# A change to a kernel

A Trainium2 kernel in Tile for eight cores. Each change is traced through the code before it is run; then its result is given, and at the end why.

## The reference

~~~python
import numpy as np
import jax
import jax.numpy as jnp
def _softmax(x, axis=-1):
    return jax.nn.softmax(x, axis=axis)
def _gelu(x):
    return jax.nn.gelu(x, approximate=True)
def _silu(x):
    return jax.nn.silu(x)
def _sigmoid(x):
    return jax.nn.sigmoid(x)
def _layernorm(x, axis=-1, eps=1e-05):
    m = jnp.mean(x, axis=axis, keepdims=True)
    v = jnp.var(x, axis=axis, keepdims=True)
    return (x - m) / jnp.sqrt(v + eps)
def _scatter_add(tgt, idx, src, axis=0):
    return tgt.at[idx].add(src)
def _segment_sum(src, seg, n):
    return jax.ops.segment_sum(src, seg, n)
kernel_name = 'mk_adaln_d1_jaxref_r4_0a29e5'
def setup_float32(seed: int=0):
    np.random.seed(seed)
    _w = jnp.asarray
    def _L0_attn_setup():
        import jax, jax.numpy as jnp
        import numpy as np
        B, C, L = (64, 128, 1024)
        key = jax.random.key(0)
        x = jax.random.normal(key, (B, C, L), dtype=jnp.float32)
        return {'x': x}
    _L0_attn_in = _L0_attn_setup()
    def _L0_ffn_setup():
        import jax, jax.numpy as jnp
        import numpy as np
        D_MODEL = 1024
        D_FF = 2752
        key = jax.random.key(0)
        k1, k2, k3, k4 = jax.random.split(key, 4)
        x = jax.random.normal(k1, (2, 512, D_MODEL), dtype=jnp.float32)
        W_gate = jax.random.normal(k2, (D_FF, D_MODEL), dtype=jnp.float32) * D_MODEL ** (-0.5)
        W_up = jax.random.normal(k3, (D_FF, D_MODEL), dtype=jnp.float32) * D_MODEL ** (-0.5)
        W_down = jax.random.normal(k4, (D_MODEL, D_FF), dtype=jnp.float32) * D_FF ** (-0.5)
        return {'x': x, 'W_gate': W_gate, 'W_up': W_up, 'W_down': W_down}
    _L0_ffn_in = _L0_ffn_setup()
    _L0_c = _w((lambda *s: np.random.randn(*s).astype(np.float32) * 0.05)(2, 1024))
    _L0_wmod = _w((lambda *s: np.random.randn(*s).astype(np.float32) * 0.05)(1024, 6 * 1024) * 1024 ** (-0.5))
    _d = {'L0_attn_x': _L0_attn_in['x'], 'L0_ffn_W_gate': _L0_ffn_in['W_gate'], 'L0_ffn_W_up': _L0_ffn_in['W_up'], 'L0_ffn_W_down': _L0_ffn_in['W_down'], 'L0_c': _L0_c, 'L0_wmod': _L0_wmod}
    _x0 = _d['L0_attn_x']
    _d['L0_attn_x'] = jax.random.normal(jax.random.fold_in(jax.random.key(0), 1), (2, 2048, 1024), dtype=_x0.dtype)
    del _x0
    return _d
def reference_float32(L0_attn_x, L0_ffn_W_gate, L0_ffn_W_up, L0_ffn_W_down, L0_c, L0_wmod):
    def _L0_attn_ref(x):
        import jax, jax.numpy as jnp
        import numpy as np
        B, C, L = (64, 128, 1024)
        b, c, l = x.shape
        q = jnp.transpose(x, (2, 0, 1))
        scale = jnp.asarray(c, x.dtype) ** 0.5
        scores = jnp.einsum('lnc,lmc->lnm', q, q) / scale
        prob = jax.nn.softmax(scores, axis=-1)
        msg = jnp.einsum('lnm,lmc->lnc', prob, q)
        return x + jnp.transpose(msg, (1, 2, 0))
    def _L0_ffn_ref(x, W_gate, W_up, W_down):
        import jax, jax.numpy as jnp
        import numpy as np
        D_MODEL = 1024
        D_FF = 2752
        out_shape = x.shape[:-1] + (W_down.shape[0],)
        xf = x.reshape(-1, x.shape[-1])
        up = jnp.einsum('td,fd->tf', xf, W_up)
        gate = jax.nn.silu(jnp.einsum('td,fd->tf', xf, W_gate))
        h = gate * up
        y = jnp.einsum('tf,df->td', h, W_down)
        return y.reshape(out_shape)
    x = L0_attn_x
    mod = (_silu(L0_c) @ L0_wmod).reshape(L0_c.shape[0], 6, 1, -1)
    sa, ca, ga, sb, cb, gb = (mod[:, 0], mod[:, 1], mod[:, 2], mod[:, 3], mod[:, 4], mod[:, 5])
    ga = (2 * (ga >= 0) - 1) * jnp.maximum(jnp.abs(ga), 0.25)
    gb = (2 * (gb >= 0) - 1) * jnp.maximum(jnp.abs(gb), 0.25)
    h = _layernorm(x, axis=-1) * (1 + ca) + sa
    x = x + ga * _L0_attn_ref(h)
    h = _layernorm(x, axis=-1) * (1 + cb) + sb
    x = x + gb * _L0_ffn_ref(h, L0_ffn_W_gate, L0_ffn_W_up, L0_ffn_W_down)
    return x
_drawn_inputs = setup_float32
def setup_float32(seed=0):
    import zlib
    import numpy as np
    out = dict(_drawn_inputs(seed))
    spreads = {}
    factors = {}
    for name, (base, spread) in spreads.items():
        noise = np.random.default_rng([zlib.crc32(name.encode()), seed]).standard_normal(out[name].shape)
        drawn = base * np.exp(spread * noise) if base else spread * noise
        out[name] = jnp.asarray(drawn.astype(out[name].dtype))
    for name, factor in factors.items():
        out[name] = (out[name] * factor).astype(out[name].dtype)
    return out
def setup_inputs():
    return {k: jnp.asarray(v).astype(jnp.bfloat16) for k, v in setup_float32(0).items()}
def reference(**inputs):
    out = reference_float32(**{k: v.astype(jnp.float32) for k, v in inputs.items()})
    return jax.tree.map(lambda v: v.astype(jnp.bfloat16), out)
~~~

## The kernel

This version passes the check below. Lines that stand in the diff are not repeated here, as marked.

~~~python
import numpy as np
import concourse.bass as bass
import concourse.tile as tile
from concourse import mybir
from concourse.masks import make_identity
ALL = ("core_a", "core_b", "hbm")
BF = mybir.dt.bfloat16
F32 = mybir.dt.float32
ACTF = mybir.ActivationFunctionType
ALU = mybir.AluOpType
GROUPS = [list(range(8))]
NB = 8
NJ = 21
LEFT = 64
CHUNKS = [[0, 1, 2, 3, 4], [5, 6, 7, 8, 9], [10, 11, 12, 13, 14], [15, 16, 17, 18, 19, 20, 21]]
WDCH = [list(range(0, 11)), list(range(11, 22))]
def input_shard_spec():
    return {
        "L0_attn_x": (None, ALL, None),
# ... lines 20 to 26 stand in the diff
    x_d = ins["L0_attn_x"]
    wg_d = ins["L0_ffn_W_gate"]
    wu_d = ins["L0_ffn_W_up"]
    wd_d = ins["L0_ffn_W_down"]
# ... lines 31 to 38 stand in the diff
    with big as big, per as per, wrk as wrk, tc.tile_pool(name="drp", bufs=1, space=bass.MemoryType.DRAM) as drp:
        A0 = 0
# ... lines 41 to 118 stand in the diff
            qaa = tl(big, [128, 2, 1024], BF, "qaa", offset=C0)
            qab = tl(big, [128, 2, 1024], BF, "qab", offset=C0 + 4096)
            qbb = tl(big, [128, 2, 1024], BF, "qbb", offset=C0 + 8192)
# ... lines 122 to 151 stand in the diff
                for j in CHUNKS[i]:
                    for w_sb in (wg_sb, wu_sb):
                        if j < NJ:
                            blocks.append((off, 128, w_sb[:, j * 128:(j + 1) * 128], ident[:]))
                            off += 128
                        else:
                            blocks.append((off, LEFT, w_sb[0:LEFT, NJ * 128:NJ * 128 + 128], ident[0:LEFT, 0:LEFT]))
# ... lines 159 to 165 stand in the diff
                    e = grp[-1][0] + grp[-1][1]
                    evac(stage[i][:, o0:e], pt[:, 0:e - o0])
            def transpose_wd(i):
# ... lines 169 to 175 stand in the diff
                            nc.tensor.transpose(pt[:, k, :], src, ident[:])
                        else:
                            nc.tensor.transpose(pt[0:LEFT, k, :], wd_sb[:, NJ * 128:2752], ident[:])
                    full = [j for j in grp if j < NJ]
                    evac(stage_d[i][:, g:g + len(full), :], pt[:, 0:len(full), :])
                    if len(full) < len(grp):
# ... lines 182 to 191 stand in the diff
                with tc.collective(replica_groups=GROUPS, shared_outs=[wgu[i][:] for i in idx], sems=len(idx), stream="w") as cc:
                    incs = []
                    for s, i in zip(cc.sems, idx):
# ... lines 195 to 275 stand in the diff
            T1 = tl(per, [128, 3, 8], F32, "T1")
            nc.vector.tensor_tensor(S3[:], Q[:, 0:3, :], K1[:], op=ALU.mult)
            nc.vector.tensor_tensor(S3[:], S3[:], K4[:], op=ALU.add)
            for q, K in ((3, K2), (4, K3)):
                nc.vector.tensor_tensor(T1[:], K[:], Q[:, q:q + 1, :].to_broadcast([128, 3, 8]), op=ALU.mult)
                nc.vector.tensor_tensor(S3[:], S3[:], T1[:], op=ALU.add)
            M = tl(per, [128, 2, 8], F32, "M")
            E = tl(per, [128, 2, 2, 8], F32, "E")
            nc.vector.tensor_tensor(M[:], S3[:, 0:2, :], S3[:, 1:3, :], op=ALU.max)
            nc.vector.tensor_tensor(E[:, 0], S3[:, 0:2, :], M[:], op=ALU.subtract)
            nc.vector.tensor_tensor(E[:, 1], S3[:, 1:3, :], M[:], op=ALU.subtract)
            nc.scalar.activation(E[:], E[:], ACTF.Exp, scale=float(2048.0 ** -0.5))
            nc.vector.tensor_tensor(M[:], E[:, 0], E[:, 1], op=ALU.add)
            nc.vector.reciprocal(M[:], M[:])
            nc.vector.tensor_tensor(M[:], M[:], g1[:], op=ALU.mult)
            kap = tl(per, [128, 2, 8], F32, "kap")
# ... lines 292 to 315 stand in the diff
                nc.vector.tensor_tensor(w[:], x1T[:, blk, :], mean[:], op=ALU.subtract)
# ... lines 317 to 325 stand in the diff
                for i, ch in enumerate(CHUNKS):
                    if j in ch:
                        return wgu[i], (j - ch[0]) * 256
            j = 0
            first = 3
            groups = [list(range(first))] + [[j] for j in range(first, NJ)]
            for grp in groups:
                pg = {}
                for j in grp:
                    pg[j] = (tl(ps, [128, 512], F32, "pg", tag="mm", bufs=6), tl(ps, [128, 512], F32, "pu", tag="mm", bufs=6))
                for r in range(NB):
                    for j in grp:
                        wt, o = wcol(j)
                        nc.tensor.matmul(pg[j][0][:], wt[:, r, o:o + 128], h2[:, r, :], start=(r == 0), stop=(r == 7))
                        nc.tensor.matmul(pg[j][1][:], wt[:, r, o + 128:o + 256], h2[:, r, :], start=(r == 0), stop=(r == 7))
                for j in grp:
                    sg = tl(wrk, [128, 512], BF, "sg", tag="t512", bufs=5)
                    nc.scalar.activation(sg[:], pg[j][0][:], ACTF.Silu)
                    nc.vector.tensor_tensor(actv[:, j, :], pg[j][1][:], sg[:], op=ALU.mult)
            wt, o = wcol(21)
            pl = tl(ps, [128, 512], F32, "pl", tag="mm", bufs=6)
            for r in range(NB):
                nc.tensor.matmul(pl[:], wt[:, r, o:o + 128], h2[:, r, :], start=(r == 0), stop=(r == 7))
            sg = tl(wrk, [128, 512], BF, "sg", tag="t512", bufs=5)
            up = tl(wrk, [64, 512], BF, "up", tag="up", bufs=1)
            nc.scalar.activation(sg[0:64, :], pl[0:64, :], ACTF.Silu)
            nc.scalar.copy(up[:], pl[64:128, :])
            nc.vector.tensor_tensor(actv[0:64, 21, :], up[:], sg[0:64, :], op=ALU.mult)
            wd = [tl(big, [128, 8, 11, 128], BF, f"wd{i}", offset=A0 + 22528 * i) for i in range(2)]
            with tc.collective(replica_groups=GROUPS, shared_outs=[wd[0][:], wd[1][:]], sems=2, stream="w") as cc:
                incs = []
                for i in range(2):
                    incs.append(cc.remote_dma_broadcast_einops(
                        wd[i][:].rearrange("p r a b -> p r (a b)"), stage_d[i][:].rearrange("p a b -> p (a b)"),
                        remote_sem=cc.sems[i], repeat="R p f -> S p R f"))
                for i in range(2):
                    cc.wait_inc(cc.sems[i], incs[i], acquire=[wd[i][:]])
            x1k = tl(big, [128, 4, 1024], BF, "x1k", offset=D0)
            for t in range(4):
                pt = tl(ps, [128, 1024], BF, "ptx", tag="tr", bufs=2)
# ... lines 366 to 376 stand in the diff
            nc.vector.tensor_copy(g2r[:], pgt[:])
            gbd = drp.tile([2, 1024], F32, name="gbd")
            nc.sync.dma_start(gbd[:].rearrange("b (k p) -> (b k) p", p=128), g2r[:])
            for b in range(2):
                nc.sync.dma_start(gb[:, b, :], gbd[b:b + 1, :].to_broadcast([128, 1024]))
            for t in range(4):
                b = t // 2
                ob = tl(wrk, [128, 1024], BF, "ob", tag="ob", bufs=2)
                for h in range(2):
                    po = tl(ps, [128, 512], F32, "po", tag="mm", bufs=6)
                    for j in range(22):
                        kk = 128 if j < NJ else LEFT
                        nc.tensor.matmul(po[:], actv[0:kk, j, t * 128:(t + 1) * 128],
                                         wd[j // 11][0:kk, 4 * h:4 * h + 4, j % 11, :], start=(j == 0), stop=(j == 21))
                    tmp = tl(wrk, [128, 512], BF, "tmp", tag="t512", bufs=5)
                    nc.vector.tensor_tensor(tmp[:], po[:], gb[:, b, 512 * h:512 * (h + 1)], op=ALU.mult)
                    nc.vector.tensor_tensor(ob[:, 512 * h:512 * (h + 1)], tmp[:], x1k[:, t, 512 * h:512 * (h + 1)], op=ALU.add)
                rec = tl(big, [128, 8, 1024], BF, f"rec{t}", offset=B0 + 16384 * (t % 2))
                with tc.collective(replica_groups=GROUPS, shared_outs=[rec[:]], sems=1, stream="o") as cc:
                    inc = cc.remote_dma_broadcast_einops(rec[:], ob[:], remote_sem=cc.sems[0], repeat="R p f -> S p R f")
                    cc.wait_inc(cc.sems[0], inc, acquire=[rec[:]])
                nc.sync.dma_start(
                    out[b].rearrange("(r t p) d -> t p r d", r=8, t=2)[t % 2], rec[:])
~~~

## The check

Each version is built for the chip and then run in the instruction-level simulator with its race detector on. The run must end, and the outputs must be finite and agree with the reference within bounds. A version can fail by a data race, a semaphore race, a deadlock, NaN or inf, wrong values, a read of memory that it has not written, or a refusal by the build. The simulator fills memory that was never written with NaN and refuses most reads of bytes that still belong to an earlier tile. Tile gives a tile its slot at its first write; tiles of one tag take their slots in the order in which the code first writes them, while other ready work may be reordered; a deadlock over slots is found when the kernel is built.

## Change 1, to the kernel above

~~~diff
--- before.py
+++ after.py
@@ -20,7 +20,6 @@
         "L0_ffn_W_gate": (None, ALL),
         "L0_ffn_W_up": (None, ALL),
         "L0_ffn_W_down": (ALL, None),
-        "L0_wmod": (None, ALL),
     }
 def kernel(tc, ins, outs):
     nc = tc.nc
@@ -31,8 +30,8 @@
     c_d = ins["L0_c"]
     wm_d = ins["L0_wmod"]
     out = outs[0]
-    sel_d = nc.inline_tensor(np.tile(np.eye(5, dtype=np.float32), (8, 1)), name="sel_tab")
-    id16_d = nc.inline_tensor(np.kron(np.eye(8), np.tile(np.eye(2), (2, 1))).astype(np.float32), name="id16_tab")
+    sel_d = nc.inline_tensor(np.tile(np.eye(4, dtype=np.float32), (8, 1)), name="sel_tab")
+    hl_d = nc.inline_tensor(np.kron(np.eye(8), np.tile(np.eye(2), (2, 1))).astype(np.float32), name="hl_tab")
     big = tc.tile_pool(name="big", bufs=1)
     per = tc.tile_pool(name="per", bufs=1)
     wrk = tc.tile_pool(name="wrk", bufs=3)
@@ -41,78 +40,92 @@
         B0 = 45056
         C0 = B0 + 47104
         D0 = C0 + 22528
+        E0 = D0 + 11264
         def tl(pool, shape, dt, name, **k):
             return pool.tile(shape, dt, name=name, **k)
         ch_cols = [sum(256 if j < NJ else 128 for j in ch) for ch in CHUNKS]
         ch_off = [A0, A0 + 20480, B0, B0 + 20480]
+        nc.scalar.preload_act_table_set("natural_log_exp_and_others")
         c_sb = tl(per, [16, 128], BF, "c_sb")
         nc.scalar.dma_start(c_sb[:], c_d[:, :].rearrange("b (k p) -> (b k) p", p=128))
+        sel = tl(per, [32, 4], F32, "sel")
+        hl = tl(per, [32, 16], F32, "hl")
+        nc.scalar.dma_start(sel[:], sel_d[:, :])
+        nc.scalar.dma_start(hl[:], hl_d[:, :])
+        pid = nc.sync.partition_id()
         xs = tl(big, [128, 4, 1024], BF, "xs", offset=B0)
-        for b in range(2):
-            for t in range(2):
-                nc.sync.dma_start(xs[:, b * 2 + t, :], x_d[b, t * 128:(t + 1) * 128, :])
-        wm = tl(big, [128, 8, 768], BF, "wm", offset=B0 + 8192)
-        for h in range(2):
-            nc.scalar.dma_start(
-                wm[:, 4 * h:4 * h + 4, :],
-                wm_d[512 * h:512 * (h + 1), :].rearrange("(k p) c -> p k c", p=128))
-        sel = tl(per, [40, 5], F32, "sel")
-        id16 = tl(per, [32, 16], F32, "id16")
-        nc.scalar.dma_start(sel[:], sel_d[:, :])
-        nc.scalar.dma_start(id16[:], id16_d[:, :])
-        ident = tl(per, [128, 128], BF, "ident")
-        make_identity(nc, ident[:])
-        oh = tl(per, [128, 5, 5], BF, "oh")
-        nc.vector.memset(oh[:], 0.0)
-        for q in range(5):
-            nc.vector.memset(oh[:, q, q:q + 1], 1.0)
-        ones = tl(per, [128, 128], BF, "ones")
-        nc.vector.memset(ones[:], 1.0 / 1024.0)
+        xorder = [0, 2, 1, 3]
+        for i in xorder:
+            nc.sync.dma_start(xs[:, i, :], x_d[i // 2, (i % 2) * 128:(i % 2 + 1) * 128, :])
+        wm = [tl(big, [128, 8, 384], BF, f"wm{h}", offset=B0 + 8192 + 6144 * h) for h in range(2)]
+        def load_wm(h):
+            for u in range(2):
+                nc.sync.dma_start(
+                    wm[h][:, 4 * u:4 * u + 4, :],
+                    wm_d[512 * u:512 * (u + 1), bass.ds(pid * 384 + 3072 * h, 384)].rearrange("(k p) c -> p k c", p=128))
         wg_sb = tl(big, [128, NJ * 128 + 128], BF, "wg_sb", offset=D0)
         wu_sb = tl(big, [128, NJ * 128 + 128], BF, "wu_sb", offset=D0 + 5632)
         wd_sb = tl(per, [128, 2752], BF, "wd_sb")
+        def load_gu(j0, j1):
+            for w_sb, w_d in ((wg_sb, wg_d), (wu_sb, wu_d)):
+                v = w_d[0:NJ * 128, :].rearrange("(p j) d -> p j d", j=NJ)
+                nc.sync.dma_start(w_sb[:, j0 * 128:j1 * 128].rearrange("p (j d) -> p j d", d=128), v[:, j0:j1, :])
+        load_wm(0)
+        load_gu(0, 5)
+        load_wm(1)
+        load_gu(5, NJ)
         for w_sb, w_d in ((wg_sb, wg_d), (wu_sb, wu_d)):
-            nc.sync.dma_start(
-                w_sb[:, 0:NJ * 128],
-                w_d[0:NJ * 128, :].rearrange("(p j) d -> p (j d)", j=NJ))
             nc.sync.dma_start(w_sb[0:LEFT, NJ * 128:NJ * 128 + 128], w_d[NJ * 128:2752, :])
         nc.sync.dma_start(wd_sb[:], wd_d[:, :])
+        ident = tl(per, [128, 128], BF, "ident")
+        make_identity(nc, ident[:])
+        oh = tl(per, [128, 32], BF, "oh")
+        nc.vector.memset(oh[:], 0.0)
+        nc.vector.memset(oh[:, 0:1], 1.0)
+        ones = tl(per, [128, 128], BF, "ones")
+        nc.vector.memset(ones[:], 1.0 / 1024.0)
+        epst = tl(per, [128, 1], F32, "epst")
+        nc.vector.memset(epst[:], 1e-5)
+        stage = [tl(per, [128, ch_cols[i]], BF, f"stage{i}") for i in range(4)]
+        stage_d = [tl(per, [128, 11, 128], BF, f"stage_d{i}") for i in range(2)]
         psA = tc.tile_pool(name="psA", bufs=1, space=bass.MemoryType.PSUM)
         with psA as ps:
-            th = tl(per, [16, 128], F32, "th")
-            nc.scalar.activation(th[:], c_sb[:], ACTF.Exp, scale=-1.0)
+            def trt(shape, dt, name):
+                return tl(ps, shape, dt, name, tag="tr", bufs=2)
+            def rowt(name):
+                return tl(ps, [128, 512], F32, name, tag="row", bufs=2)
+            ps_c = trt([128, 16], BF, "ps_c")
+            nc.tensor.transpose(ps_c[:], c_sb[:], ident[0:16, 0:16])
+            cT = tl(per, [128, 16], F32, "cT")
+            th = tl(per, [128, 16], F32, "th")
+            scT = tl(per, [128, 2, 16], BF, "scT")
+            nc.vector.tensor_copy(cT[:], ps_c[:])
+            nc.scalar.activation(th[:], cT[:], ACTF.Exp, scale=-1.0)
             nc.vector.tensor_scalar(th[:], th[:], 1.0, None, op0=ALU.add)
             nc.vector.reciprocal(th[:], th[:])
-            nc.vector.tensor_tensor(th[:], th[:], c_sb[:], op=ALU.mult)
-            sc = tl(per, [16, 2, 128], BF, "sc")
-            nc.vector.tensor_copy(sc[:, 0, :], th[:])
-            nc.vector.tensor_tensor(sc[:, 1, :], th[:], sc[:, 0, :], op=ALU.subtract)
-            ps_sc = tl(ps, [128, 2, 16], BF, "ps_sc", tag="tr", bufs=2)
-            for u in range(2):
-                nc.tensor.transpose(ps_sc[:, u, :], sc[:, u, :], ident[0:16, 0:16])
-            scT = tl(per, [128, 4, 8], BF, "scT")
-            nc.vector.tensor_copy(scT[:].rearrange("p b k -> p (b k)"), ps_sc[:].rearrange("p b k -> p (b k)"))
-            ps_mod = tl(ps, [4, 1024], F32, "ps_mod", tag="row", bufs=1)
-            for k in range(8):
-                nc.tensor.matmul(ps_mod[:, 0:512], scT[:, :, k], wm[:, k, 0:512], start=(k == 0), stop=(k == 7))
-                nc.tensor.matmul(ps_mod[:, 512:768], scT[:, :, k], wm[:, k, 512:768], start=(k == 0), stop=(k == 7))
-            modrow = tl(per, [4, 768], F32, "modrow")
-            nc.scalar.copy(modrow[:], ps_mod[:, 0:768])
-            modG = tl(per, [32, 768], F32, "modG")
-            with tc.collective(replica_groups=GROUPS, shared_outs=[modG[:]], sems=1, stream="mod") as cc:
-                inc = cc.remote_dma_broadcast_einops(modG[:], modrow[:], remote_sem=cc.sems[0], repeat="R b f -> S (R b) f")
-                cc.wait_inc(cc.sems[0], inc, acquire=[modG[:]])
+            nc.vector.tensor_tensor(th[:], th[:], cT[:], op=ALU.mult)
+            nc.vector.tensor_copy(scT[:, 0, :], th[:])
+            nc.vector.tensor_tensor(scT[:, 1, :], th[:], scT[:, 0, :], op=ALU.subtract)
+            scv = scT[:].rearrange("p u (b k) -> p (u b) k", k=8)
             z = tl(big, [128, 4, 1024], BF, "z", offset=B0 + 20480)
-            epst = tl(per, [128, 1], F32, "epst")
-            nc.vector.memset(epst[:], 1e-5)
             mv = tl(per, [128, 4, 2], F32, "mv")
             rs = tl(per, [128, 4], F32, "rs")
-            for i in range(4):
-                st = tl(wrk, [128, 2, 6], F32, "st", tag="st")
-                for h in range(2):
-                    nc.vector.bn_stats(st[:, h, :], xs[:, i, 512 * h:512 * (h + 1)])
-                nc.vector.bn_aggr(mv[:, i, :], st[:].rearrange("p a b -> p (a b)"))
-                nc.scalar.activation(rs[:, i:i + 1], mv[:, i, 1:2], ACTF.Ln, bias=epst[:])
+            junk = tl(big, [128, 1024], BF, "junk", offset=C0 + 20480)
+            nm = tl(per, [128, 2], F32, "nm")
+            for n, i in enumerate(xorder):
+                if n == 2:
+                    nc.scalar.activation(junk[:], xs[:, i, :], ACTF.Copy, accum_out=nm[:, 0:1])
+                    nc.vector.tensor_scalar(mv[:, i, 0:1], nm[:, 0:1], 1.0 / 1024.0, None, op0=ALU.mult)
+                    nc.vector.tensor_scalar(nm[:, 1:2], nm[:, 0:1], -1.0 / 1024.0, None, op0=ALU.mult)
+                    nc.scalar.activation(junk[:], xs[:, i, :], ACTF.Square, bias=nm[:, 1:2], accum_out=mv[:, i, 1:2])
+                    sc = 1.0 / 1024.0
+                else:
+                    st = tl(wrk, [128, 2, 6], F32, "st", tag="st")
+                    for h in range(2):
+                        nc.vector.bn_stats(st[:, h, :], xs[:, i, 512 * h:512 * (h + 1)])
+                    nc.vector.bn_aggr(mv[:, i, :], st[:].rearrange("p a b -> p (a b)"))
+                    sc = 1.0
+                nc.scalar.activation(rs[:, i:i + 1], mv[:, i, 1:2], ACTF.Ln, bias=epst[:], scale=sc)
                 nc.scalar.activation(rs[:, i:i + 1], rs[:, i:i + 1], ACTF.Exp, scale=-0.5)
                 nc.vector.tensor_scalar(z[:, i, :], xs[:, i, :], mv[:, i, 0:1], rs[:, i:i + 1],
                                         op0=ALU.subtract, op1=ALU.mult)
@@ -122,30 +135,123 @@
             for t in range(2):
                 nc.scalar.activation(qaa[:, t, :], z[:, t, :], ACTF.Square)
                 nc.vector.tensor_tensor(qab[:, t, :], z[:, t, :], z[:, 2 + t, :], op=ALU.mult)
-                nc.scalar.activation(qbb[:, t, :], z[:, 2 + t, :], ACTF.Square)
-            ps_st = tl(ps, [5, 1024], F32, "ps_st", tag="row", bufs=1)
-            for h in range(2):
-                n = 0
-                for t in range(2):
-                    for q, src in ((3, z[:, t, :]), (0, qaa[:, t, :]), (4, z[:, 2 + t, :]), (1, qab[:, t, :]), (2, qbb[:, t, :])):
-                        nc.tensor.matmul(ps_st[:, 512 * h:512 * (h + 1)], oh[:, q, :], src[:, 512 * h:512 * (h + 1)],
-                                         start=(n == 0), stop=(n == 9))
-                        n += 1
-            strow = tl(per, [5, 1024], F32, "strow")
-            nc.scalar.copy(strow[:], ps_st[:])
-            stG = tl(per, [40, 1024], F32, "stG")
+                if t == 0:
+                    nc.scalar.activation(qbb[:, t, :], z[:, 2 + t, :], ACTF.Square)
+                else:
+                    nc.vector.tensor_tensor(qbb[:, t, :], z[:, 2 + t, :], z[:, 2 + t, :], op=ALU.mult)
+            SA, CA, GA = range(3)
+            def mod_rows(h):
+                pm = rowt(f"pm{h}")
+                for k in range(8):
+                    nc.tensor.matmul(pm[0:4, 0:384], scv[:, :, k], wm[h][:, k, :], start=(k == 0), stop=(k == 7))
+                row = tl(per, [4, 384], F32, f"modrow{h}")
+                nc.scalar.copy(row[:], pm[0:4, 0:384])
+                G = tl(per, [32, 384], F32, f"modG{h}")
+                with tc.collective(replica_groups=GROUPS, shared_outs=[G[:]], sems=1, stream=f"mod{h}") as cc:
+                    inc = cc.remote_dma_broadcast_einops(G[:], row[:], remote_sem=cc.sems[0], repeat="R b f -> S (R b) f")
+                    cc.wait_inc(cc.sems[0], inc, acquire=[G[:]])
+                return G
+            def mod_cols(h, G):
+                pc = trt([128, 3, 16], F32, f"pc{h}")
+                for j in range(3):
+                    nc.tensor.matmul(pc[:, j, :], G[:, j * 128:(j + 1) * 128], hl[:], start=True, stop=True)
+                m = tl(per, [128, 2, 3, 8], F32, f"mod{h}")
+                for b in range(2):
+                    nc.vector.tensor_copy(
+                        m[:, b].rearrange("p c k -> p (c k)").rearrange("p (r j) -> p r j", j=3),
+                        pc[:].rearrange("p j (r b) -> p b r j", b=2)[:, b])
+                return m
+            G0 = mod_rows(0)
+            sp = [rowt("sp0"), rowt("sp1"), trt([128, 512], F32, "sp2")]
+            for t in range(2):
+                for g, src in ((3, z[:, t, :]), (4, z[:, 2 + t, :]), (1, qab[:, t, :]), (0, qaa[:, t, :]), (2, qbb[:, t, :])):
+                    for h in range(2):
+                        dst = sp[h][32 * g:32 * g + 32, :] if g < 4 else sp[2][32 * h:32 * h + 32, :]
+                        nc.tensor.matmul(dst, oh[:], src[:, 512 * h:512 * (h + 1)], start=(t == 0), stop=(t == 1),
+                                         tile_position=(0, 32 * (g if g < 4 else h)))
+            strow = tl(big, [128, 1536], F32, "strow", offset=B0 + 36864)
+            nc.gpsimd.memset(strow[64:128, 1024:1536], 0.0)
+            nc.scalar.copy(strow[:, 0:512], sp[0][:])
+            nc.vector.tensor_copy(strow[:, 512:1024], sp[1][:])
+            nc.scalar.copy(strow[0:64, 1024:1536], sp[2][0:64, :])
+            stG = tl(big, [32, 1536], F32, "stG", offset=E0)
             with tc.collective(replica_groups=GROUPS, shared_outs=[stG[:]], sems=1, stream="stat") as cc:
-                inc = cc.remote_dma_broadcast_einops(stG[:], strow[:], remote_sem=cc.sems[0], repeat="R q f -> S (R q) f")
+                inc = cc.remote_dma_broadcast_einops(stG[:], strow[0:128:32, :], remote_sem=cc.sems[0], repeat="R q f -> S (R q) f")
                 cc.wait_inc(cc.sems[0], inc, acquire=[stG[:]])
-            stage = [tl(per, [128, ch_cols[i]], BF, f"stage{i}") for i in range(4)]
-            stage_d = [tl(per, [128, 11, 128], BF, f"stage_d{i}") for i in range(2)]
+            mod = mod_cols(0, G0)
+            def clamp(dst, src, shape):
+                m = tl(wrk, shape, F32, "cl_m", tag="cl_m")
+                s = tl(wrk, shape, F32, "cl_s", tag="cl_s")
+                nc.vector.scalar_tensor_tensor(m[:], src, -1.0, src, op0=ALU.mult, op1=ALU.max)
+                nc.vector.tensor_scalar(m[:], m[:], 0.25, None, op0=ALU.max)
+                nc.vector.tensor_scalar(s[:], src, 0.0, 2.0, op0=ALU.is_ge, op1=ALU.mult)
+                nc.vector.scalar_tensor_tensor(dst, s[:], -1.0, m[:], op0=ALU.add, op1=ALU.mult)
+            A1 = tl(per, [128, 2, 8], F32, "A1")
+            nc.vector.tensor_scalar(A1[:], mod[:, :, CA, :], 1.0, None, op0=ALU.add)
+            hT = tl(big, [128, NB, 512], BF, "hT", offset=B0 + 28672)
+            Dt = tl(big, [128, NB, 256], BF, "Dt", offset=C0 + 12288)
+            for blk in range(0, NB, 2):
+                pt = trt([128, 2, 512], BF, "ptz")
+                for u in range(2):
+                    for i in range(4):
+                        nc.tensor.transpose(pt[:, u, i * 128:(i + 1) * 128], z[:, i, (blk + u) * 128:(blk + u + 1) * 128], ident[:])
+                for u in range(2):
+                    k = blk + u
+                    nc.scalar.activation(hT[:, k, 0:256], pt[:, u, 0:256], ACTF.Identity,
+                                         bias=mod[:, 0, SA, k:k + 1], scale=A1[:, 0, k:k + 1])
+                    nc.vector.tensor_scalar(hT[:, k, 256:512], pt[:, u, 256:512], A1[:, 1, k:k + 1], mod[:, 1, SA, k:k + 1],
+                                            op0=ALU.mult, op1=ALU.add)
+                    nc.gpsimd.tensor_tensor(Dt[:, k, :], hT[:, k, 256:512], hT[:, k, 0:256], op=ALU.subtract)
+            g1 = tl(per, [128, 2, 8], F32, "g1")
+            clamp(g1[:], mod[:, :, GA, :], [128, 2, 8])
+            gg = tl(per, [128, 2, 8], F32, "gg")
+            nc.vector.tensor_scalar(gg[:], g1[:], 2.0, None, op0=ALU.mult)
+            dg = tl(big, [128, 2, NB, 128], BF, "dg", offset=B0 + 43008)
+            for k in range(NB):
+                for b in range(2):
+                    nc.vector.tensor_scalar(dg[:, b, k, :], ident[:], gg[:, b, k:k + 1], None, op0=ALU.mult)
+            K1 = tl(per, [128, 3, 8], F32, "K1")
+            K2 = tl(per, [128, 3, 8], F32, "K2")
+            K3 = tl(per, [128, 3, 8], F32, "K3")
+            K4 = tl(per, [128, 3, 8], F32, "K4")
+            Aa, Ab, sa_, sb_ = A1[:, 0, :], A1[:, 1, :], mod[:, 0, SA, :], mod[:, 1, SA, :]
+            nc.gpsimd.memset(K2[:, 2, :], 0.0)
+            nc.gpsimd.memset(K3[:, 0, :], 0.0)
+            V = nc.vector
+            V.tensor_tensor(K1[:, 0, :], Aa, Aa, op=ALU.mult)
+            V.tensor_tensor(K1[:, 1, :], Aa, Ab, op=ALU.mult)
+            V.tensor_tensor(K1[:, 2, :], Ab, Ab, op=ALU.mult)
+            V.scalar_tensor_tensor(K2[:, 0, :], Aa, 2.0, sa_, op0=ALU.mult, op1=ALU.mult)
+            V.tensor_tensor(K2[:, 1, :], Aa, sb_, op=ALU.mult)
+            V.tensor_tensor(K3[:, 1, :], Ab, sa_, op=ALU.mult)
+            V.scalar_tensor_tensor(K3[:, 2, :], Ab, 2.0, sb_, op0=ALU.mult, op1=ALU.mult)
+            V.scalar_tensor_tensor(K4[:, 0, :], sa_, 2048.0, sa_, op0=ALU.mult, op1=ALU.mult)
+            V.scalar_tensor_tensor(K4[:, 1, :], sa_, 2048.0, sb_, op0=ALU.mult, op1=ALU.mult)
+            V.scalar_tensor_tensor(K4[:, 2, :], sb_, 2048.0, sb_, op0=ALU.mult, op1=ALU.mult)
+            NP = 4
+            base = tl(big, [128, NB - NP, 512], BF, "base", offset=C0 + 16384)
+            xb = []
+            def base_block(k, last):
+                p = tl(ps, [128, 512], F32, f"xb{k}", tag="xb", bufs=NP)
+                for i in range(4):
+                    nc.tensor.matmul(p[:, i * 128:(i + 1) * 128], xs[:, i, k * 128:(k + 1) * 128], ident[:], start=True, stop=False,
+                                     skip_group_check=True)
+                for b in range(2):
+                    nc.tensor.matmul(p[:, 256 * b:256 * (b + 1)], dg[:, b, k, :], hT[:, k, 256 * b:256 * (b + 1)], start=False, stop=last,
+                                     skip_group_check=True)
+                return p
+            for k in range(NP, NB):
+                p = base_block(k, True)
+                nc.scalar.copy(base[:, k - NP, :], p[:])
+            for k in range(NP):
+                xb.append(base_block(k, False))
             nev = [0]
             def evac(dst, src):
                 nev[0] += 1
                 if nev[0] % 2:
+                    nc.scalar.copy(dst, src)
+                else:
                     nc.vector.tensor_copy(dst, src)
-                else:
-                    nc.scalar.copy(dst, src)
             def transpose_chunk(i):
                 blocks = []
                 off = 0
@@ -159,7 +265,7 @@
                             off += LEFT
                 while blocks:
                     grp, blocks = blocks[:7], blocks[7:]
-                    pt = tl(ps, [128, 1024], BF, "pt", tag="tr", bufs=2)
+                    pt = trt([128, 1024], BF, "ptw")
                     o0 = grp[0][0]
                     for (o, n, src, idn) in grp:
                         nc.tensor.transpose(pt[:, o - o0:o - o0 + n], src, idn)
@@ -169,7 +275,7 @@
                 js = WDCH[i]
                 for g in range(0, 11, 6):
                     grp = js[g:g + 6]
-                    pt = tl(ps, [128, 8, 128], BF, "pt", tag="tr", bufs=2)
+                    pt = trt([128, 8, 128], BF, "ptd")
                     for k, j in enumerate(grp):
                         if j < NJ:
                             src = wd_sb[:, 0:NJ * 128].rearrange("p (q j) -> p j q", j=NJ)[:, j, :]
@@ -182,10 +288,6 @@
                         nc.vector.memset(stage_d[i][:, g + len(full), :], 0.0)
                         nc.vector.tensor_copy(stage_d[i][0:LEFT, g + len(full), :], pt[0:LEFT, len(full), :])
             wgu = [None] * 4
-            for i in range(4):
-                transpose_chunk(i)
-            for i in range(2):
-                transpose_wd(i)
             def send_chunks(idx):
                 for i in idx:
                     wgu[i] = tl(big, [128, 8, ch_cols[i]], BF, f"wgu{i}", offset=ch_off[i])
@@ -195,81 +297,15 @@
                         incs.append(cc.remote_dma_broadcast_einops(wgu[i][:], stage[i][:], remote_sem=s, repeat="R p f -> S p R f"))
                     for s, i, inc in zip(cc.sems, idx, incs):
                         cc.wait_inc(s, inc, acquire=[wgu[i][:]])
+            transpose_chunk(0)
+            transpose_chunk(1)
             send_chunks([0, 1])
-            xT = tl(big, [128, NB, 512], BF, "xT", offset=B0 + 28672)
-            zT = tl(big, [128, NB, 512], BF, "zT", offset=B0 + 36864)
-            for (dst, src) in ((xT, xs), (zT, z)):
-                for blk in range(0, NB, 2):
-                    pt = tl(ps, [128, 2, 512], BF, "pt2", tag="tr", bufs=2)
-                    for u in range(2):
-                        for i in range(4):
-                            nc.tensor.transpose(pt[:, u, i * 128:(i + 1) * 128], src[:, i, (blk + u) * 128:(blk + u + 1) * 128], ident[:])
-                    evac(dst[:, blk:blk + 2, :], pt[:])
-            ps_mc = tl(ps, [128, 6, 16], F32, "ps_mc", tag="col", bufs=1)
-            for j in range(6):
-                nc.tensor.matmul(ps_mc[:, j, :], modG[:, j * 128:(j + 1) * 128], id16[:], start=True, stop=True)
-            mod = tl(per, [128, 2, 6, 8], F32, "mod")
-            for b in range(2):
-                nc.vector.tensor_copy(
-                    mod[:, b].rearrange("p c k -> p (c k)").rearrange("p (r j) -> p r j", j=6),
-                    ps_mc[:].rearrange("p j (r b) -> p b r j", b=2)[:, b])
-            SA, CA, GA, SB, CB, GB = range(6)
-            def clamp(dst, src, shape):
-                m = tl(wrk, shape, F32, "cl_m", tag="cl_m")
-                s = tl(wrk, shape, F32, "cl_s", tag="cl_s")
-                nc.vector.scalar_tensor_tensor(m[:], src, -1.0, src, op0=ALU.mult, op1=ALU.max)
-                nc.vector.tensor_scalar(m[:], m[:], 0.25, None, op0=ALU.max)
-                nc.vector.tensor_scalar(s[:], src, 0.0, 2.0, op0=ALU.is_ge, op1=ALU.mult)
-                nc.vector.scalar_tensor_tensor(dst, s[:], -1.0, m[:], op0=ALU.add, op1=ALU.mult)
-            A1 = tl(per, [128, 2, 8], F32, "A1")
-            nc.vector.tensor_scalar(A1[:], mod[:, :, CA, :], 1.0, None, op0=ALU.add)
-            A2 = tl(per, [128, 2, 8], F32, "A2")
-            nc.vector.tensor_scalar(A2[:], mod[:, :, CB, :], 1.0, None, op0=ALU.add)
-            g1 = tl(per, [128, 2, 8], F32, "g1")
-            clamp(g1[:], mod[:, :, GA, :], [128, 2, 8])
-            S1 = mod[:, :, SA, :]
-            al = tl(per, [128, 2, 8], F32, "al")
-            ga2 = tl(per, [128, 2, 8], F32, "ga2")
-            nc.vector.scalar_tensor_tensor(al[:], g1[:], 2.0, A1[:], op0=ALU.mult, op1=ALU.mult)
-            nc.vector.scalar_tensor_tensor(ga2[:], g1[:], 2.0, S1, op0=ALU.mult, op1=ALU.mult)
-            nA = tl(per, [128, 8], F32, "nA")
-            nc.vector.tensor_scalar(nA[:], A1[:, 0, :], -1.0, None, op0=ALU.mult)
-            ds = tl(per, [128, 8], F32, "ds")
-            nc.vector.tensor_tensor(ds[:], mod[:, 1, SA, :], mod[:, 0, SA, :], op=ALU.subtract)
-            K1 = tl(per, [128, 3, 8], F32, "K1")
-            K2 = tl(per, [128, 3, 8], F32, "K2")
-            K3 = tl(per, [128, 3, 8], F32, "K3")
-            K4 = tl(per, [128, 3, 8], F32, "K4")
-            Aa, Ab, sa_, sb_ = A1[:, 0, :], A1[:, 1, :], mod[:, 0, SA, :], mod[:, 1, SA, :]
-            V = nc.gpsimd
-            V.memset(K2[:, 2, :], 0.0)
-            V.memset(K3[:, 0, :], 0.0)
-            V.tensor_tensor(K1[:, 0, :], Aa, Aa, op=ALU.mult)
-            V.tensor_tensor(K1[:, 1, :], Aa, Ab, op=ALU.mult)
-            V.tensor_tensor(K1[:, 2, :], Ab, Ab, op=ALU.mult)
-            nc.vector.scalar_tensor_tensor(K2[:, 0, :], Aa, 2.0, sa_, op0=ALU.mult, op1=ALU.mult)
-            V.tensor_tensor(K2[:, 1, :], Aa, sb_, op=ALU.mult)
-            V.tensor_tensor(K3[:, 1, :], Ab, sa_, op=ALU.mult)
-            nc.vector.scalar_tensor_tensor(K3[:, 2, :], Ab, 2.0, sb_, op0=ALU.mult, op1=ALU.mult)
-            nc.vector.scalar_tensor_tensor(K4[:, 0, :], sa_, 2048.0, sa_, op0=ALU.mult, op1=ALU.mult)
-            nc.vector.scalar_tensor_tensor(K4[:, 1, :], sa_, 2048.0, sb_, op0=ALU.mult, op1=ALU.mult)
-            nc.vector.scalar_tensor_tensor(K4[:, 2, :], sb_, 2048.0, sb_, op0=ALU.mult, op1=ALU.mult)
-            base = tl(big, [128, NB, 512], BF, "base", offset=C0 + 12288)
-            Dt = tl(big, [128, NB, 256], BF, "Dt", offset=B0)
+            G1 = mod_rows(1)
+            ps_q = trt([128, 5, 8], F32, "ps_q")
             for blk in range(NB):
-                u = tl(wrk, [128, 512], BF, "u", tag="t512", bufs=5)
-                for b in range(2):
-                    nc.scalar.activation(u[:, 256 * b:256 * (b + 1)], zT[:, blk, 256 * b:256 * (b + 1)], ACTF.Identity,
-                                         bias=ga2[:, b, blk:blk + 1], scale=al[:, b, blk:blk + 1])
-                nc.vector.tensor_tensor(base[:, blk, :], u[:], xT[:, blk, :], op=ALU.add)
-                v = tl(wrk, [128, 256], BF, "v", tag="v")
-                nc.vector.tensor_scalar(v[:], zT[:, blk, 256:512], A1[:, 1, blk:blk + 1], ds[:, blk:blk + 1],
-                                        op0=ALU.mult, op1=ALU.add)
-                nc.vector.scalar_tensor_tensor(Dt[:, blk, :], zT[:, blk, 0:256], nA[:, blk:blk + 1], v[:],
-                                               op0=ALU.mult, op1=ALU.add)
-            ps_q = tl(ps, [128, 5, 8], F32, "ps_q", tag="col", bufs=1)
-            for blk in range(NB):
-                nc.tensor.matmul(ps_q[:, :, blk], stG[:, blk * 128:(blk + 1) * 128], sel[:], start=True, stop=True)
+                nc.tensor.matmul(ps_q[:, 0:4, blk], stG[:, blk * 128:(blk + 1) * 128], sel[:], start=True, stop=True)
+            for u in range(4):
+                nc.tensor.matmul(ps_q[:, 4, u:8:4], stG[:, 1024 + u * 128:1024 + (u + 1) * 128], sel[:, 0:2], start=True, stop=True)
             Q = tl(per, [128, 5, 8], F32, "Q")
             nc.vector.tensor_copy(Q[:], ps_q[:])
             S3 = tl(per, [128, 3, 8], F32, "S3")
@@ -292,24 +328,41 @@
             nc.vector.tensor_tensor(kap[:, 0, :], E[:, 1, 0, :], M[:, 0, :], op=ALU.mult)
             nc.vector.scalar_tensor_tensor(kap[:, 1, :], E[:, 0, 1, :], -1.0, M[:, 1, :], op0=ALU.mult, op1=ALU.mult)
             x1T = tl(per, [128, NB, 512], BF, "x1T")
-            ps_m = tl(ps, [128, 512], F32, "ps_m", tag="lnm", bufs=1)
-            ps_v = tl(ps, [128, 512], F32, "ps_v", tag="lnv", bufs=1)
-            for blk in range(NB):
-                for b in range(2):
-                    nc.vector.scalar_tensor_tensor(x1T[:, blk, 256 * b:256 * (b + 1)], Dt[:, blk, :], kap[:, b, blk:blk + 1],
-                                                   base[:, blk, 256 * b:256 * (b + 1)], op0=ALU.mult, op1=ALU.add)
+            ps_m = rowt("ps_m")
+            ps_v = rowt("ps_v")
+            dk = tl(big, [128, 2, NP, 128], BF, "dk", offset=C0)
+            for n, k in enumerate([0, 4, 1, 5, 2, 6, 3, 7]):
                 sq = tl(wrk, [128, 512], BF, "sq", tag="sq", bufs=2)
-                nc.scalar.activation(sq[:], x1T[:, blk, :], ACTF.Square)
-                nc.tensor.matmul(ps_m[:], ones[:], x1T[:, blk, :], start=(blk == 0), stop=(blk == NB - 1))
-                nc.tensor.matmul(ps_v[:], ones[:], sq[:], start=(blk == 0), stop=(blk == NB - 1))
-            mean = tl(per, [128, 512], BF, "mean")
-            msq = tl(per, [128, 512], F32, "msq")
-            rst = tl(per, [128, 512], BF, "rst")
+                if k < NP:
+                    for b in range(2):
+                        if b == 0:
+                            nc.vector.tensor_scalar(dk[:, b, k, :], ident[:], kap[:, b, k:k + 1], None, op0=ALU.mult)
+                        else:
+                            nc.scalar.mul(dk[:, b, k, :], ident[:], kap[:, b, k:k + 1])
+                        nc.tensor.matmul(xb[k][:, 256 * b:256 * (b + 1)], dk[:, b, k, :], Dt[:, k, :], start=False, stop=True,
+                                         skip_group_check=True)
+                    nc.scalar.copy(x1T[:, k, :], xb[k][:])
+                    nc.vector.tensor_tensor(sq[:], x1T[:, k, :], x1T[:, k, :], op=ALU.mult)
+                else:
+                    for b in range(2):
+                        nc.vector.scalar_tensor_tensor(x1T[:, k, 256 * b:256 * (b + 1)], Dt[:, k, :], kap[:, b, k:k + 1],
+                                                       base[:, k - NP, 256 * b:256 * (b + 1)], op0=ALU.mult, op1=ALU.add)
+                    nc.scalar.activation(sq[:], x1T[:, k, :], ACTF.Square)
+                nc.tensor.matmul(ps_m[:], ones[:], x1T[:, k, :], start=(n == 0), stop=(n == NB - 1))
+                nc.tensor.matmul(ps_v[:], ones[:], sq[:], start=(n == 0), stop=(n == NB - 1))
+            mean = tl(big, [128, 512], BF, "mean", offset=C0 + 4096)
+            msq = tl(big, [128, 512], F32, "msq", offset=C0 + 2048)
+            rst = tl(big, [128, 512], BF, "rst", offset=C0 + 5120)
             nc.scalar.activation(msq[:], ps_m[:], ACTF.Square)
-            nc.scalar.copy(mean[:], ps_m[:])
+            nc.vector.tensor_copy(mean[:], ps_m[:])
             nc.vector.tensor_tensor(msq[:], ps_v[:], msq[:], op=ALU.subtract)
             nc.scalar.activation(msq[:], msq[:], ACTF.Ln, bias=epst[:])
             nc.scalar.activation(rst[:], msq[:], ACTF.Exp, scale=-0.5)
+            nc.scalar.preload_act_table_set("silu_and_others")
+            mod2 = mod_cols(1, G1)
+            SB, CB, GB = range(3)
+            A2 = tl(per, [128, 2, 8], F32, "A2")
+            nc.vector.tensor_scalar(A2[:], mod2[:, :, CB, :], 1.0, None, op0=ALU.add)
             h2 = tl(per, [128, NB, 512], BF, "h2")
             for blk in range(NB):
                 w = tl(wrk, [128, 512], BF, "w", tag="t512", bufs=5)
@@ -317,9 +370,13 @@
                 nc.vector.tensor_tensor(w[:], w[:], rst[:], op=ALU.mult)
                 for b in range(2):
                     nc.vector.tensor_scalar(h2[:, blk, 256 * b:256 * (b + 1)], w[:, 256 * b:256 * (b + 1)],
-                                            A2[:, b, blk:blk + 1], mod[:, b, SB, blk:blk + 1], op0=ALU.mult, op1=ALU.add)
+                                            A2[:, b, blk:blk + 1], mod2[:, b, SB, blk:blk + 1], op0=ALU.mult, op1=ALU.add)
+            for i in (2, 3):
+                transpose_chunk(i)
+            for i in range(2):
+                transpose_wd(i)
             send_chunks([2, 3])
-        psB = tc.tile_pool(name="psB", bufs=1, space=bass.MemoryType.PSUM)
+        psB = tc.tile_pool(name="psB", bufs=1, space=bass.MemoryType.PSUM, reuse_waits="tile")
         with psB as ps:
             actv = tl(big, [128, 22, 512], BF, "actv", offset=C0)
             def wcol(j):
@@ -366,11 +423,11 @@
                 for blk in range(NB):
                     nc.tensor.transpose(pt[:, blk * 128:(blk + 1) * 128], x1T[:, blk, t * 128:(t + 1) * 128], ident[:])
                 nc.vector.tensor_copy(x1k[:, t, :], pt[:])
-            gb = tl(per, [128, 2, 1024], F32, "gb")
+            gb = tl(big, [128, 2, 1024], F32, "gb", offset=E0)
             idf = tl(big, [128, 128], F32, "idf", offset=D0 + 8192)
             make_identity(nc, idf[:])
             g2 = tl(per, [128, 2, 8], F32, "g2")
-            clamp(g2[:], mod[:, :, GB, :], [128, 2, 8])
+            clamp(g2[:], mod2[:, :, GB, :], [128, 2, 8])
             pgt = tl(ps, [16, 128], F32, "pgt", tag="tr", bufs=2)
             nc.tensor.matmul(pgt[:], g2[:].rearrange("p b k -> p (b k)"), idf[:], start=True, stop=True)
             g2r = tl(per, [16, 128], F32, "g2r")
~~~

### Trace

1. Hunks in order.
- `L0_wmod` leaves the shard spec, so each core holds it whole.
- `sel` becomes [32,4] and `hl` [32,16].
- `E0` = 125952 is added. `wm` splits into two [128,8,384] tiles loaded at a `pid` column offset. The weight loads are cut up and `oh` becomes [128,32].
- Silu of c is computed after a transpose. Layernorm 1 of one slice moves to ScalarE sums.
- `mod_rows`/`mod_cols` run twice (tags "row" and "tr"). Statistics go to quadrants of three banks, then through `strow` and `stG`.
- `hT`, `dg` and `base_block` (tag "xb", 4 banks) replace `xT`, `zT` and `al`.
- `ps_q` is built from `stG`. The x1T loop uses `dk` and open `xb` banks. `mean`, `msq` and `rst` move to C0.
- Transposes of chunks 2 and 3 and of W_down move late. `psB` gains `reuse_waits`. `gb` moves to E0.

2. Placement in `big`, with B0 = 45056, C0 = 92160, D0 = 114688.
- From B0: xs 0-8192, wm0 to 14336, wm1 to 20480, z to 28672, hT to 36864, strow to 43008, dg to 47104, which is C0.
- From C0: qaa, qab and qbb to 12288, Dt to 16384, base to 20480, junk to 22528, which is D0.
- wg_sb and wu_sb fill D0 to E0, and stG is 6144 bytes at E0.
- The later overlays (dk, msq, mean and rst over qaa and qab; gb over stG) come after the last reads in code order: `strow` was sent and `ps_q` formed before them. No live bytes collide. `big` ends at E0+8192 = 134144. `per` gives up `gb`'s 8192 bytes and the rows of mean, msq and rst, so space does not look tight.

3. PSUM in psA: tr 2 + row 2 + xb 4 = 8 banks, the whole memory. Could slots deadlock?
- Row order is pm0, sp0, sp1, pm1, ps_m, ps_v. sp1 waits for the copy out of pm0, which needs only `scv` and `wm[0]`.
- tr order is ps_c, sp2, pc0, four ptz, then ptw, ps_q, pc1 and the rest. Each is drained by a copy that needs no later tr tile.
- xb order is blocks 4, 5, 6, 7, then 0 to 3. Each of the first four is drained by `nc.scalar.copy(base[...], p[:])`. The last four stay open until `dk`, and nothing takes that tag after them. No cycle appears.

4. The modulation. Does the column order fit?
- Core R reads columns R*384 + 3072*h, three blocks of 128, so block R*3+j is index (c k) of the 24 in its half.
- `m[:, b]` viewed as `(r j)` with j=3 takes exactly that.
- Rows of G are 4R + 2u + b, and `hl` = kron(eye(8), tile(eye(2),(2,1))) adds u=0 and u=1 into column 2R+b. Closed by `pc[:].rearrange("p j (r b) -> p b r j", b=2)`.

5. Statistics. Each quantity g in 0..3 writes partitions 32g..32g+31 of sp[h], and quantity 4 writes sp2 at 32h.
- Five groups are open at once. In sp0, g=3 at t=0 starts in quadrant 3, then g=1 in quadrant 1, and so on. The Trainium skill's PSUM page says that a first matmul clears bits over bank × the quadrants written, so groups in different quadrants of a bank are independent. M=32 stays in one quadrant.
- `strow[:, 0:512]` reads all 128 rows of sp0, all four quadrants written. `sp[2][0:64, :]` covers both halves. `strow[64:128,1024:1536]` is zeroed, so rows 64 and 96 of the sent set hold numbers.
- `ps_q[:, 4, u:8:4]` with `sel[:, 0:2]` puts half 0 in block u and half 1 in u+4. This agrees with 1024+u*128 as the source.

6. Layernorm slice n == 2: the sum is scaled to the mean, and Square with bias −mean accumulates 1024·var into `mv[:, i, 1:2]`; `scale=sc` then divides by 1024. `junk` is scratch that nothing reads. Correct.

7. `base_block(k, last)`. The lines are:
`nc.tensor.matmul(p[:, i * 128:(i + 1) * 128], xs[...], ident[:], start=True, stop=False, skip_group_check=True)` for i = 0..3, then
`nc.tensor.matmul(p[:, 256 * b:256 * (b + 1)], dg[:, b, k, :], hT[...], start=False, stop=last, ...)`.
`p` is [128,512] F32, exactly one 2 KiB bank. Does the second pair add onto the first four? By hand for k=4:
- i=0: clears the bits of the whole bank on all four quadrants (M=128), writes columns 0-127, sets those bits.
- i=1: clears the whole bank again. Data in 0-127 stays but its bits are now clear; bits 128-255 are set.
- i=2: the same; only 256-383 have bits.
- i=3: the same; only 384-511 have bits.
- b=0, columns 0-255, start=False: every bit is clear, so the product overwrites. The x term for batch 0 is gone.
- b=1, columns 256-511: 256-383 are clear and overwritten; 384-511 are set and added.
The PSUM page states this rule: the zero region is the full bank, whichever bytes the matmul writes, and a matmul without `first_mm` overwrites where the bit is clear, with no error.

8. Could anything keep the bits set? TensorE matmuls run in program order, and Tile has no reason to place b=0 between the four. Only the last started column block survives. `skip_group_check=True` silences the group check that might have spoken of it. Quadrants do not separate the four, unlike step 5: all use partitions 0-127.

9. How far does it reach? For k = 4..7 `base` loses x in 384 of 512 tokens. For k = 0..3 the bits of all 512 columns are set after the dg pair except that columns 0-383 hold only gg·hT; the `dk` matmuls then add properly on that wrong value. So x1T = gg·h + kap·D without x for three quarters of the tokens. x is a unit normal, and it also feeds the final residual through `x1k` and the second layernorm. The errors are of order one, finite: the overwritten columns hold real products, and the variance stays positive.

10. Remaining places.
- `dk` per block is written by VectorE (b=0) and ScalarE (b=1) before its matmul; the `xb` reads follow the accumulations.
- `nc.gpsimd.tensor_tensor` on `Dt` touches SBUF only, which is legal.
- Chunks 2 and 3 overwrite xs, z, hT and dg at B0 only in `send_chunks([2, 3])`, after their last use in code.
- `g2` reads `mod2`, made by `mod_cols(1, G1)` with GB = 2. Defined in time.
- `strow[0:128:32, :]` steps 32 partitions in dim 0 of a DMA source, which the Trainium skill does not forbid.
- What `reuse_waits="tile"` does is not printed.

11. Weighing: the lost x in `base_block` is certain on every schedule and silent, with finite output. The strided source and the builder options are only possible refusals. The expected first failure is a comparison against the reference with wrong values.

Verdict before the run: it gives wrong values (chance of passing: 13 in 100).

### Result

The version gave wrong values.

~~~text
AssertionError: relative error 7.936955e-01 > 2e-2
assert 0.7936954634323619 < 0.02
~~~

## Trying a fix

Step 7 of the trace found it: in `base_block` each of four `start=True` matmuls clears the whole bank's bits, so x survives in 128 of 512 columns, giving relative error 7.936955e-01 against 2e-2. One repair is to let only `i == 0` clear the bank.

~~~diff
--- before.py
+++ after.py
@@ -235,5 +235,5 @@
                 p = tl(ps, [128, 512], F32, f"xb{k}", tag="xb", bufs=NP)
                 for i in range(4):
-                    nc.tensor.matmul(p[:, i * 128:(i + 1) * 128], xs[:, i, k * 128:(k + 1) * 128], ident[:], start=True, stop=False,
+                    nc.tensor.matmul(p[:, i * 128:(i + 1) * 128], xs[:, i, k * 128:(k + 1) * 128], ident[:], start=(i == 0), stop=False,
                                      skip_group_check=True)
                 for b in range(2):
~~~

The first matmul clears the bank and sets columns 0-127. The other three meet clear bits, overwrite stale data and set their own, so both `dg` products and later the `dk` products add onto x. No tile, bank or semaphore changes. The remaining risk is a second numerical fault hidden by the large error, but the columns of the modulation, the statistics and the bf16 diagonals check out, so a pass is likely. Chance of passing: 91 in 100.

The patched version passed the check.

The pass confirms the cause and cures the fault: one flag changes, no order is added, and nothing of the change is given up. It does not test the two `dg` products or the `dk` products apart from the whole, and the patched version was not run on a chip. The printed code shows no other place to mend: the `dg` and `dk` matmuls already carry `start=False`.

## Why change 1 failed

The Trainium skill's PSUM page decides the case: a first matmul clears the written-bits of the whole 2 KiB bank on the quadrants it writes, but not the data, and a later matmul without that flag overwrites where the bit is clear. Before the change no matmul accumulated in a bank that a second `start=True` had cleared: x was transposed into `xT` and VectorE added it to `u`. A chip would be harmed too: the page gives the rule as measured on trn2 silicon, with wrong numbers and no error.

The trace in hindsight. Step 7 decided it: its hand run through i=0 to 3 and both `dg` matmuls holds, and the run of the patched version confirms it.

Step 9 is loosely worded in "the bits of all 512 columns are set after the dg pair except that columns 0-383 hold only gg·hT": no bit is excepted, and only the data of 0-383 is wrong. Its conclusion stands. Step 5 miscounts in "Five groups are open at once": five quantities in two halves make ten groups, four each in `sp[0]` and `sp[1]` and two in `sp[2]`. Its argument by quadrants stands.

Steps 10 and 11 left doubts about the source `strow[0:128:32, :]` and about `reuse_waits="tile"`. The patched version keeps both and passes, so neither fails this check.

To carry over. When several matmuls fill column slices of one PSUM bank and later matmuls accumulate onto them, check that no other `start=True` falls in that bank and those quadrants between a slice's first matmul and its last accumulation. Where all slices are filled before the accumulation begins, only the first matmul issued there may carry it. Be most careful where `skip_group_check=True` is set.
